# A change to a kernel

A Trainium2 kernel in raw Bass. Each change is traced through the code before it is run; then its result is given, and at the end why.

## The inputs

From the reference program:

~~~python
kernel_name = 'mk_pixart_resid_d1_seqx_r2_c351b1'
~~~

The reference program's inputs, by name, type and shape:

~~~text
x: float32 [8, 512, 512]
ctx_1024: float32 [8, 512, 512]
condB_pt: float32 [8]
_lenS2: int32 [8]
L0_xcond_W_a: float32 [512, 512]
L0_xcond_W_c: float32 [512, 1024]
L0_ffn_slot_init: float32 [64, 512]
L0_ffn_w1: float32 [1024, 256]
L0_ffn_b1: float32 [256]
L0_ffn_w2: float32 [256, 64]
L0_ffn_b2: float32 [64]
L0_ffn_tau: float32 [1]
L0_ffn_Wih: float32 [1536, 512]
L0_ffn_Whh: float32 [1536, 512]
L0_ffn_bih: float32 [1536]
L0_ffn_bhh: float32 [1536]
L0_ffn_wq: float32 [512, 128]
L0_ffn_bq: float32 [128]
L0_ffn_wk: float32 [512, 128]
L0_ffn_bk: float32 [128]
L0_ffn_wv: float32 [512, 512]
L0_ffn_bv: float32 [512]
L0_ffn_ln_g: float32 [512]
L0_ffn_ln_b: float32 [512]
L0_ffn_wvp: float32 [512, 512]
L0_ffn_bvp: float32 [512]
L0_ffn_wo: float32 [512, 512]
L0_ffn_bo: float32 [512]
~~~

## The kernel

This version passes the check below. Parts that the changes do not touch are left out, as marked.

~~~python
from contextlib import ExitStack
import concourse.bass as bass
from concourse import mybir
import numpy as np
F32, F32R, I32 = mybir.dt.float32, mybir.dt.float32r, mybir.dt.int32
ALU, ACT, AX = mybir.AluOpType, mybir.ActivationFunctionType, mybir.AxisListType
P = 128
NB, T, D = 8, 512, 512
KC = D // P
TPB = T // P
NT = NB * TPB
NPAIR = NB // 2
NS, TOPK = 64, 8
DQ, DH = D // 4, D // 2
HC = DH // P
GC = 3 * KC
REACH = 16.0
DEV = 128.0
WIN = 34
UNI, WS = WIN, WIN + 2
WG = 3
NG = -(-NB // WG)
# ... lines 23 to 30 stand in the diff
    return not is_int(v) or lo <= v < hi
def wait(eng, sem, value):
    if not is_int(value) or value > 0:
        eng.wait_ge(sem, value)
def wait_apart(eng, sem, value, aside):
    wait(eng, sem, value)
    if not is_int(value):
        eng.sem_inc(aside, 1)
def program(nc, d):
    ctx = ExitStack()
    ctx.enter_context(nc.allow_non_contiguous_dma(reason="a few hundred window positions, once"))
# ... lines 42 to 45 left out
    def place(name, shape, dt, where):
        size = int(np.prod(shape[1:])) * 4
        at = cursor[where]
        cursor[where] = -(-(at + size) // 32) * 32
        return nc.alloc_sbuf_tensor_at(name, shape, dt, offset=at)
# ... lines 51 to 65 stand in the diff
    region("b1", cursor["x"])
    WihT = place("WihT", [P, KC, 3 * D], F32, "b1")
    Wv = place("Wv", [P, KC, D], F32, "b1")
    Wq = place("Wq", [P, KC, DQ], F32, "b1")
# ... lines 70 to 74 left out
    xhT_hi = place("xhT_hi", [P, 2 * KC, T], F32R, "a2")
    xhT_lo = place("xhT_lo", [P, 2 * KC, T], F32R, "a2")
    region("early", a2_start)
    Wc2_raw = place("Wc2_raw", [P, KC, D], F32, "early")
    w1_raw = place("w1_raw", [P, KC, DH], F32, "early")
    w1b = place("w1b", [P, KC, DH], F32, "early")
# ... lines 81 to 94 stand in the diff
    xs = place("xs", [P, D], F32, "a2")
    h1T = place("h1T", [P, HC, T], F32, "a2")
    region("early2", cursor["a2"] - HC * T * 4)
    EW_hi = nc.alloc_sbuf_tensor_at("EW_hi", [WP, NG, D], F32R, offset=cursor["early2"] - NG * D * 4)
# ... lines 99 to 108 left out
    sc = place("sc", [P, NPAIR, P], F32, "b2")
    at = place("at", [P, NPAIR, P], F32, "b2")
    atT = place("atT", [P, NPAIR, P], F32, "b2")
    yn = place("yn", [P, 2, D], F32, "b2")
# ... lines 113 to 118 stand in the diff
    siT = place("siT", [P, KC, SLOTS], F32, "keep")
    ghT = place("ghT", [P, GC, NS], F32, "keep")
    Wp = place("Wp", [P, KC, D], F32, "keep")
    ident = place("ident", [P, P], F32, "keep")
    ones = place("ones", [P, P], F32, "keep")
    A2 = place("A2", [P, TPB, 2 * NS], F32, "keep")
    slotT = place("slotT", [P, KC, NS], F32, "keep")
# ... lines 126 to 132 stand in the diff
    neghalf, half = small("neghalf", 1), small("halfmask", 2)
    st1, mr1, ve1, nm1 = small("st1", 6), small("mr1", 2), small("ve1", 1), small("nm1", 1)
    st2, mr2, ve2 = small("st2", 6), small("mr2", 2), small("ve2", 1)
    negmax, e, esum, erec = small("negmax", 1), small("e", WS), small("esum", 1), small("erec", 1)
    stack = small("stack", WP)
# ... lines 138 to 147 stand in the diff
    lrow = early("lrow", TPB)
    pw, wast, wsi, wsf, widx = (early(n, NG, t) for n, t in
# ... lines 150 to 170 stand in the diff
    def S(name):
        if name not in sems:
            sems[name] = ctx.enter_context(nc.semaphore("s_" + name))
        return sems[name]
    def bc(ap, n, axis):
        shape = list(ap.shape)
        return ap.unsqueeze(axis).broadcast_to(shape[:axis] + [n] + shape[axis:])
    def mm3(pe, out, w_hi, w_lo, m_hi, m_lo, start, stop):
        pe.matmul(out, w_hi, m_hi, start=start, stop=False)
        pe.matmul(out, w_lo, m_hi, start=False, stop=False)
        return pe.matmul(out, w_hi, m_lo, start=False, stop=stop)
    x_v = d["x"].rearrange("(t p) n -> p t n", p=P)
    o_v = d["out"].rearrange("(t p) n -> p t n", p=P)
    def chunks(name, lo=0, n=KC):
        return d[name][lo * P:(lo + n) * P, :].rearrange("(c p) n -> p c n", p=P)
# ... lines 186 to 188 left out
        for dst, src in ((geo[0:WP, :], d["geo"]), (jrow[:, :], d["jrow"]), (prow[:, :], d["p"]),
                         (leni[:, :], d["len"])):
# ... lines 191 to 242 left out
    def _(pool):
# ... lines 244 to 247 left out
        pool.memset(A2[:, :, :], 0.0).then_inc(S("const"), 1)
        pool.wait_ge(S("zero"), 2)
        pool.affine_select(out=ident[:, :], in_=ident[:, :], compare_op=ALU.not_equal, fill=1.0, base=0,
                           pattern=[[-1, P]], channel_multiplier=1).then_inc(S("ident"), 1)
        pool.affine_select(out=half[:, 0:1], in_=half[:, 0:1], compare_op=ALU.is_gt, fill=0.0, base=NS,
                           pattern=[[0, 1]], channel_multiplier=-1).then_inc(S("half"), 1)
        pool.affine_select(out=half[:, 1:2], in_=half[:, 1:2], compare_op=ALU.is_ge, fill=0.0, base=-NS,
                           pattern=[[0, 1]], channel_multiplier=1).then_inc(S("half"), 1)
        pool.wait_ge(S("rowi"), 1)
# ... lines 257 to 262 stand in the diff
            pool.tensor_scalar(ve1[:, :], mr1[:, 1:2], EPS, None, ALU.add).then_inc(S("ve1"), 1)
            wait_apart(pool, S("ve1"), t + 1, S("aside_pool"))
            pool.tensor_tensor(mr1[:, 1:2], ve1[:, :], neghalf[:, :], ALU.pow).then_inc(S("rs1"), 1)
# ... lines 266 to 287 stand in the diff
            step(0, j)
# ... lines 289 to 296 stand in the diff
            pool.tensor_tensor(gd[:, c % 2, :].rearrange("p (b s) -> p b s", b=NB), bc(slotT[:, c, :], NB, 1),
                               gn[:, c % 2, :].rearrange("p (b s) -> p b s", b=NB), ALU.subtract).then_inc(S("gd"), 1)
        for g in range(NPAIR):
            pool.wait_ge(S("agb"), g + 1)
            pool.tensor_scalar(veb[:, :], mrb[:, 1:2], EPS, None, ALU.add).then_inc(S("veb"), 1)
            pool.wait_ge(S("veb"), g + 1)
            pool.tensor_tensor(mrb[:, 1:2], veb[:, :], neghalf[:, :], ALU.pow).then_inc(S("rsb"), 1)
# ... lines 304 to 306 left out
        def alpha_tiles(g):
            for i in range(2 * TPB):
                wait_apart(pool, S("oc"), 2 * TPB * g + i - 3, S("aside_pool"))
                par, q = i // TPB, i % TPB
# ... lines 311 to 316 left out
    def _(v):
        count = {}
        def link(ins, name):
            count[name] = count.get(name, 0) + 1
            ins.then_inc(S(name), 1)
            v.wait_ge(S(name), count[name])
# ... lines 323 to 347 left out
        link(v.tensor_reduce(anyv[:, :], r3(vlo[:, :])[:, :, 0:WIN], AX.X, ALU.max), "win")
        link(v.tensor_scalar(madd[:, :], vlo[:, :], 1.0, MASKED, ALU.subtract, ALU.mult), "win")
        link(v.memset(r3(madd)[:, :, UNI:WS], -MASKED), "win")
# ... lines 351 to 366 stand in the diff
        v.wait_ge(S("encWT"), KC)
        v.wait_ge(S("gall"), 1)
# ... lines 369 to 378 left out
        for c in range(KC):
            v.wait_ge(S("g_mm"), c + 1)
            src = banks[4 + c][:, 0:NB * WS]
            link(v.tensor_copy(G_hi[:, c, :], src), "g")
            v.tensor_tensor(G_lo[:, c, :], src, G_hi[:, c, :].bitcast(F32), ALU.subtract).then_inc(S("g_lo"), 1)
        v.wait_ge(S("gw"), 1)
        link(v.tensor_scalar(gw[0:WP, :], gw[0:WP, :], geo[0:WP, 1:2], None, ALU.max), "rt")
        for g in range(NG):
            v.wait_ge(S("ew_mm"), g + 1)
# ... lines 388 to 426 stand in the diff
                v.tensor_scalar(den[:, :], SI[:, KC * NS:(KC + 1) * NS], 1e-8, None, ALU.add).then_inc(S("den"), 1)
                v.wait_ge(S("den"), b + 1)
                v.reciprocal(den[:, :], den[:, :]).then_inc(S("rden"), 1)
# ... lines 430 to 448 stand in the diff
                v.wait_ge(S("rc"), s + 1)
                wait(v, S("at"), s)
                st = stack[:, :].rearrange("p (a n) -> p a n", a=3)
                v.tensor_scalar(st[:, 0, :].bitcast(F32R), e[:, :], erec[:, :], None, ALU.mult).then_inc(S("eh"), 1)
                v.tensor_scalar(st[:, 2, :].bitcast(F32R), e[:, :], erec[:, :], None, ALU.mult)
# ... lines 454 to 459 stand in the diff
                wait(v, S("h"), s + 2)
                v.bn_stats(st1[:, :], xin[:, j2, :]).then_inc(S("st1"), 1)
                wait_apart(v, S("st1"), s + 3, S("aside_v"))
                v.bn_aggr(mr1[:, :], st1[:, :]).then_inc(S("ag1"), 1)
            if live(s + 1):
# ... lines 465 to 470 stand in the diff
                v.reciprocal(krec[:, :], ksum[:, :]).then_inc(S("kr"), 1)
                v.wait_ge(S("kr"), k + 1)
                wait(v, S("si"), k - TPB + 1)
                v.tensor_scalar(A2[:, j, bass.ds(par * NS, NS)], kept[:, :], krec[:, :], None, ALU.mult).then_inc(S("a2"), 1)
                v.wait_ge(S("mr2all"), k + 1)
# ... lines 476 to 491 stand in the diff
            v.bn_stats(st1[:, :], xin[:, t, :]).then_inc(S("st1"), 1)
            v.wait_ge(S("st1"), t + 1)
            v.bn_aggr(mr1[:, :], st1[:, :]).then_inc(S("ag1"), 1)
        low_h(0)
        for it in range(3):
# ... lines 497 to 501 left out
        for it in range(NB - 1, NB + 3):
# ... lines 503 to 535 left out
        for g in range(NPAIR):
# ... lines 537 to 542 left out
            wait(v, S("ytr"), g - 1)
            v.tensor_scalar(yn[:, g % 2, :], yb[:, :], mrb[:, 0:1], mrb[:, 1:2], ALU.subtract, ALU.mult).then_inc(S("yn"), 1)
            v.wait_ge(S("yn"), g + 1)
        with v.Fori(0, NPAIR) as g:
            for i in range(2 * TPB):
                t = 2 * TPB * g + i
                v.wait_ge(S("oc"), t + 1)
# ... lines 550 to 566 stand in the diff
        act.wait_ge(S("gexp"), 1)
        act.mul(gall[:, :], gall[:, :], 1.0 / T).then_inc(S("gall"), 1)
        for c in range(KC):
            act.wait_ge(S("wp_mm"), c + 1)
            act.copy(Wp[:, c, :], banks[c][:, :]).then_inc(S("wp"), 1)
        def high_h(t):
            act.wait_ge(S("t1"), t + 1)
            act.copy(hT_hi[:, :, :], trH[:, :].rearrange("p (c n) -> p c n", c=KC)).then_inc(S("hh"), 1)
        def step(it, j):
# ... lines 576 to 585 stand in the diff
                dst = slice((j - 2) % TPB * P, (j - 2) % TPB * P + P)
# ... lines 587 to 616 stand in the diff
        high_h(0)
        for it in range(3):
# ... lines 619 to 623 left out
        for it in range(NB - 1, NB + 3):
            for j in range(TPB):
                step(it, j)
        for c in range(KC):
# ... lines 628 to 633 left out
            act.activation(gn[:, w, :], gn[:, w, :], ACT.Tanh, bias=bih[:, 2 * KC + c:2 * KC + c + 1]).then_inc(S("gn"), 1)
        for n, (dst, bias) in enumerate(((qT, bq), (kT, bk))):
            act.wait_ge(S("qk"), n + 1)
            act.activation(dst[:, :], banks[n][:, :], ACT.Identity, bias=bias[:, :]).then_inc(S("qkT"), 1)
        act.wait_ge(S("smx"), 1)
        for g in range(NPAIR):
            act.activation(at[:, g, :], sc[:, g, :], ACT.Exp, bias=nmax4[:, g:g + 1],
                           accum_out=asum4[:, g:g + 1]).then_inc(S("sex"), 1)
# ... lines 642 to 648 stand in the diff
                act.activation(ynT[:, g % 2, c, :], banks[g % 2][:, c * P:(c + 1) * P], ACT.Identity,
                               bias=lnb[:, c:c + 1], scale=lng[:, c:c + 1]).then_inc(S("ynT"), 1)
            act.wait_ge(S("sv_mm"), g + 1)
# ... lines 652 to 657 stand in the diff
            pe.wait_ge(S(f"encw{g}"), 16)
        for c in range(KC):
            for g in range(NG):
                last = pe.transpose(banks[c][:, g * WP:(g + 1) * WP], encw[:, g, c * P:(c + 1) * P], ident[0:WP, 0:WP])
            last.then_inc(S("encT"), 1)
# ... lines 663 to 665 left out
        with pe.If(f > 0):
            pe.sem_inc(S("u_read"), 1)
            with pe.Fori(0, NB * KC) as i:
                pe.wait_ge(S("u_in"), 16 * i + 16)
                pe.wait_ge(S("u_out"), i + 1)
                for l in range(TPB):
                    last = pe.matmul(banks[7][:, 0:1], encf[:, l, :], gall[:, bass.ds(l * NB + i // KC, 1)],
                                     start=l == 0, stop=l == TPB - 1)
                last.then_inc(S("u_mm"), 1)
                pe.wait_ge(S("u_mm"), i + 1)
                pe.sem_inc(S("u_read"), 1)
# ... lines 677 to 682 stand in the diff
                                 start=k == 0, stop=k == KC - 1)
            last.then_inc(S("g_mm"), 1)
        pe.wait_ge(S("in_wc1"), 16)
        for g in range(NG):
            for k in range(KC):
# ... lines 688 to 767 stand in the diff
                pe.wait_ge(S("xl"), TPB * (b + 1))
                wait(pe, S("ge"), HC * (b - 1) + o + 1)
                for c in range(KC):
                    last = mm3(pe, HB[o][:, :], w1_hi[:, c, o * P:(o + 1) * P], w1_lo[:, c, o * P:(o + 1) * P],
                               xhT_hi[:, bass.ds(par * KC + c, 1), :], xhT_lo[:, bass.ds(par * KC + c, 1), :],
                               c == 0, c == KC - 1)
                last.then_inc(S("w1"), 1)
# ... lines 775 to 799 stand in the diff
        with pe.Fori(3, NB - 1) as it:
            for j in range(TPB):
                step(it, j)
        for it in range(NB - 1, NB + 3):
            for j in range(TPB):
                step(it, j)
        pe.wait_ge(S("siv"), NB)
        pe.wait_ge(S("te"), NT)
        for c in range(KC):
            for gate in range(3):
                bank = banks[3 * (c % 2) + gate]
# ... lines 811 to 881 left out
def kernel(x, ctx_1024, condB_pt, _lenS2, L0_xcond_W_a, L0_xcond_W_c, L0_ffn_slot_init, L0_ffn_w1, L0_ffn_b1,
# ... lines 883 to 889 left out
    def columns(a):
        return _np.asarray(a).reshape(-1, P).T
    def row(a):
        return _np.asarray(a).reshape(1, -1)
    def turned(a):
        return _np.asarray(a).T
    rows = _np.arange(WP)
    batch = _np.minimum(WG * _np.arange(NG)[None, :] + (rows // WS)[:, None], NB - 1)
    geo = _np.concatenate([(rows % WS)[:, None], (rows % WS == UNI)[:, None], T * batch], axis=1)
    half = _np.arange(P) // NS
    data = {
# ... lines 901 to 912 stand in the diff
    }
    nc = _bacc.Bacc("TRN2", target_bir_lowering=False, num_devices=1)
# ... lines 915 to 923 left out
~~~

## The check

Each version is built for the chip and then run in the instruction-level simulator with its race detector on. The run must end, and the outputs must be finite and agree with the reference within bounds. A version can fail by a data race, a semaphore race, a deadlock, NaN or inf, wrong values, a read of memory that it has not written, or a refusal by the build. The simulator fills memory that was never written with NaN and refuses most reads of bytes that still belong to an earlier tile.

## Change 1, to the kernel above

~~~diff
--- before.py
+++ after.py
@@ -23,8 +23,11 @@
 WP = WG * WS
 MASKED = 1.0e9
 EPS = 1e-5
+VECS = (("b1", HC), ("bih", GC), ("bhh", GC), ("bq", 1), ("bk", 1), ("ln_g", KC), ("ln_b", KC), ("bvp", KC))
 SLOTS = NB * NS
-LAG_TOPK, LAG_SI = 2 * TPB, 2 * TPB + 1
+LAG_BATCH = 2
+LAG_TOPK, LAG_SI = LAG_BATCH * TPB, LAG_BATCH * TPB + 1
+GATES_STEP, GATES_A = KC, 4
 def is_int(v):
     return isinstance(v, int)
 def live(v, lo=0, hi=NT):
@@ -51,15 +54,15 @@
     region("x", base)
     X = place("X", [P, NT * D], F32, "x")
     region("early_x", base + 4 * D * 4)
-    WhhT = place("WhhT", [P, KC, 3 * D], F32, "early_x")
+    WaT = place("WaT", [P, KC, D], F32, "early_x")
+    Wc1T = place("Wc1T", [P, KC, D], F32, "early_x")
     WvpT = place("WvpT", [P, KC, D], F32, "early_x")
     Wo = place("Wo", [P, KC, D], F32, "early_x")
-    WaT = place("WaT", [P, KC, D], F32, "early_x")
-    Wc1T = place("Wc1T", [P, KC, D], F32, "early_x")
+    WhhT = place("WhhT", [P, KC, 3 * D], F32, "early_x")
     assert cursor["early_x"] <= cursor["x"]
     region("a1", cursor["x"])
-    Wc2_hi = place("Wc2_hi", [P, KC, D], F32R, "a1")
-    Wc2_lo = place("Wc2_lo", [P, KC, D], F32R, "a1")
+    GW_hi = place("GW_hi", [P, KC, WS + D], F32R, "a1")
+    GW_lo = place("GW_lo", [P, KC, WS + D], F32R, "a1")
     EW3 = place("EW3", [WP, NB, D], F32R, "a1")
     G_hi = place("G_hi", [P, KC, NB * WS], F32R, "a1")
     G_lo = place("G_lo", [P, KC, NB * WS], F32R, "a1")
@@ -81,14 +84,13 @@
     encw = place("encw", [WP, NG, D], F32, "early")
     encWT = place("encWT", [P, KC, NG * WP], F32, "early")
     encf = place("encf", [P, TPB, P], F32, "early")
-    bor = place("bor", [1, D], F32, "early")
     w2_raw = place("w2_raw", [P, HC, NS], F32, "early")
     assert cursor["early"] <= cursor["a2"]
     w1_hi = place("w1_hi", [P, KC, DH], F32R, "a2")
     w1_lo = place("w1_lo", [P, KC, DH], F32R, "a2")
     hT_hi = place("hT_hi", [P, KC, P], F32R, "a2")
     hT_lo = place("hT_lo", [P, KC, P], F32R, "a2")
-    hn = place("hn", [P, 2, D], F32, "a2")
+    hn = place("hn", [P, D], F32, "a2")
     xin = place("xin", [P, TPB, D], F32, "a2")
     th = place("th", [P, D], F32, "a2")
     xh = place("xh", [P, D], F32, "a2")
@@ -113,6 +115,8 @@
     ynT = place("ynT", [P, 2, KC, P], F32, "b2")
     SV = place("SV", [P, NPAIR, D], F32, "b2")
     stage = place("stage", [P, 4, P], F32, "b2")
+    nmax4, asum4, arec4 = (place(n, [P, NPAIR], F32, "b2") for n in ("nmax4", "asum4", "arec4"))
+    stb, mrb, veb = (place(n, [P, w], F32, "b2") for n, w in (("stb", 6), ("mrb", 2), ("veb", 1)))
     assert cursor["b2"] <= persist_start
     region("keep", persist_start)
     alT = place("alT", [P, NPAIR * TPB, P], F32, "keep")
@@ -126,7 +130,7 @@
     w2s = place("w2s", [P, HC, NS], F32, "keep")
     mr2all = place("mr2all", [P, 2 * NT], F32, "keep")
     rows = place("rows", [P, D], F32, "keep")
-    madd, b2s = rows[0:1, 0:NB * WS], rows[0:1, NB * WS:NB * WS + NS]
+    madd = rows[0:1, 0:NB * WS]
     bpr = rows[32:33, :]
     def small(name, cols, dt=F32, rows=P):
         return place(name, [rows, cols], dt, "keep")
@@ -138,10 +142,12 @@
     aTs = small("aTs", P, F32R)
     m8, negm8, kept, ek = small("m8", 8), small("negm8", 1), small("kept", NS), small("ek", NS)
     ksum, krec = small("ksum", 1), small("krec", 1)
+    b2s, lgs = small("b2s", NS), small("lgs", TPB * NS)
     den = small("den", NS)
-    b1, hb, slotmean, itau = small("b1", HC), small("hb", HC), small("slotmean", KC), small("itau", 1)
-    bih, bhh, brz = small("bih", GC), small("bhh", GC), small("brz", GC)
-    bq, bk, lng, lnb, bvp = small("bq", 1), small("bk", 1), small("lng", KC), small("lnb", KC), small("bvp", KC)
+    hb, slotmean, itau, brz = small("hb", HC), small("slotmean", KC), small("itau", 1), small("brz", GC)
+    vecs = small("vecs", sum(n for _, n in VECS))
+    starts = np.cumsum([0] + [n for _, n in VECS]).tolist()
+    b1, bih, bhh, bq, bk, lng, lnb, bvp = (vecs[:, a:a + n] for a, (_, n) in zip(starts, VECS))
     def early(name, cols, dt=F32, rows=P):
         return place(name, [rows, cols], dt, "early2")
     geo = early("geo", 2 + NG)
@@ -150,21 +156,23 @@
                                 (("pw", F32), ("wast", F32), ("wsi", I32), ("wsf", F32), ("widx", F32)))
     wcl, rowi, gw = early("wcl", NG), early("rowi", NG, I32), early("gw", NG)
     pall, gall = early("pall", NB), early("gall", TPB * NB)
-    b2r = early("b2r", NS, rows=1)
     jrow = early("jrow", WS, rows=1)
     prow, lenf, rast, rend, rsf, anyv = (early(n, NB, rows=1) for n in ("prow", "lenf", "rast", "rend", "rsf", "anyv"))
     leni, rsi, flag = early("leni", NB, I32, 1), early("rsi", NB, I32, 1), early("flag", 1, I32, 1)
     flagf = early("flagf", 1, rows=1)
     ridx, vlo = (early(n, NB * WS, rows=1) for n in ("ridx", "vlo"))
     assert cursor["early2"] <= persist_start
-    nmax4, asum4, arec4 = small("nmax4", NPAIR), small("asum4", NPAIR), small("arec4", NPAIR)
-    stb, mrb, veb = small("stb", 6), small("mrb", 2), small("veb", 1)
     assert cursor["keep"] <= nc.sbuf_usable_end, (cursor["keep"], nc.sbuf_usable_end)
     EW_lo = nc.alloc_sbuf_tensor_at("EW_lo", [WP, NG, D], F32R, offset=persist_start)
-    banks = [ctx.enter_context(nc.psum_tensor(f"bank{i}", [P, 512], F32)) for i in range(8)]
-    trH, trX, SA, OUT, H0, H1, LG, SI = banks
+    BANK = 512
+    psum = ctx.enter_context(nc.psum_tensor("psum", [P, 8 * BANK], F32))
+    banks = [psum[:, i * BANK:(i + 1) * BANK] for i in range(8)]
+    trH, trX, OA, OB, H0, H1, LG, SI = banks
     HB = (H0, H1)
-    ATC, ALC = 128, 256
+    HALF = D // 2
+    SC = BANK - HALF - WS
+    OUT = psum[:, 3 * BANK - HALF:3 * BANK + HALF]
+    ALC, ATC = TPB * NS, TPB * NS + P
     def tile_x(t):
         return X[:, bass.ds(t * D, D)]
     sems = {}
@@ -257,6 +265,10 @@
         for g in range(NG):
             pool.indirect_dma_start(encw[:, g, :], None, d["enc"],
                                     bass.IndirectOffsetOnAxis(ap=rowi[0:WP, g:g + 1], axis=0)).then_inc(S(f"encw{g}"), 16)
+        def keys(b):
+            at = bass.ds(b * WS, WS)
+            pool.tensor_copy(GW_hi[:, :, 0:WS], G_hi[:, :, at]).then_inc(S("keys"), 1)
+            pool.tensor_copy(GW_lo[:, :, 0:WS], G_lo[:, :, at]).then_inc(S("keys"), 1)
         def norm1(t, j):
             pool.wait_ge(S("ag1"), t + 1)
             wait_apart(pool, S("h"), t, S("aside_pool"))
@@ -266,22 +278,28 @@
             wait_apart(pool, S("rs1"), t + 1, S("aside_pool"))
             pool.tensor_scalar(nm1[:, :], mr1[:, 0:1], mr1[:, 1:2], -1.0, ALU.mult, ALU.mult).then_inc(S("nm1"), 1)
             pool.wait_ge(S("nm1"), t + 1)
-            wait_apart(pool, S("t1"), t - 1, S("aside_pool"))
-            pool.tensor_scalar(hn[:, j % 2, :], xin[:, j, :], mr1[:, 1:2], nm1[:, :],
+            wait_apart(pool, S("t1"), t, S("aside_pool"))
+            pool.tensor_scalar(hn[:, :], xin[:, j, :], mr1[:, 1:2], nm1[:, :],
                                ALU.mult, ALU.add).then_inc(S("h"), 1)
         def step(it, j):
             s = TPB * it + j
+            r = s - 1
+            if live(r):
+                wait_apart(pool, S("th"), r + 1, S("aside_pool"))
+                pool.tensor_tensor(tile_x(r), xin[:, (j - 1) % TPB, :], th[:, :], ALU.add).then_inc(S("x2"), 1)
+                wait_apart(pool, S("ag2"), r + 1, S("aside_pool"))
+                pool.tensor_scalar(ve2[:, :], mr2[:, 1:2], EPS, None, ALU.add).then_inc(S("ve2"), 1)
+                pool.wait_ge(S("ve2"), r + 1)
+                pool.tensor_tensor(mr2[:, 1:2], ve2[:, :], neghalf[:, :], ALU.pow).then_inc(S("rs2"), 1)
+                pool.wait_ge(S("rs2"), r + 1)
+                pool.tensor_copy(mr2all[:, bass.ds(2 * r, 2)], mr2[:, :]).then_inc(S("mr2all"), 1)
+            if j == TPB - 1 and live(it + 1, 0, NB):
+                wait_apart(pool, S("sc"), s + 1, S("aside_pool"))
+                keys(it + 1)
             if live(s + 2):
                 norm1(s + 2, (j + 2) % TPB)
-            if live(s):
-                wait_apart(pool, S("th"), s + 1, S("aside_pool"))
-                pool.tensor_tensor(tile_x(s), xin[:, j, :], th[:, :], ALU.add).then_inc(S("x2"), 1)
-                wait_apart(pool, S("ag2"), s + 1, S("aside_pool"))
-                pool.tensor_scalar(ve2[:, :], mr2[:, 1:2], EPS, None, ALU.add).then_inc(S("ve2"), 1)
-                pool.wait_ge(S("ve2"), s + 1)
-                pool.tensor_tensor(mr2[:, 1:2], ve2[:, :], neghalf[:, :], ALU.pow).then_inc(S("rs2"), 1)
-                pool.wait_ge(S("rs2"), s + 1)
-                pool.tensor_copy(mr2all[:, bass.ds(2 * s, 2)], mr2[:, :]).then_inc(S("mr2all"), 1)
+        pool.wait_ge(S("g_lo"), KC)
+        keys(0)
         norm1(0, 0)
         norm1(1, 1)
         for j in range(TPB):
@@ -289,8 +307,8 @@
         with pool.Fori(1, NB - 1) as it:
             for j in range(TPB):
                 step(it, j)
-        for j in range(TPB):
-            step(NB - 1, j)
+        for j in range(TPB + 1):
+            step(NB - 1 + j // TPB, j % TPB)
         for c in range(KC):
             pool.wait_ge(S("gn"), c + 1)
             pool.wait_ge(S("snt"), c - 1) if c > 1 else None
@@ -351,16 +369,23 @@
         link(v.tensor_scalar(r3(madd)[:, :, UNI:UNI + 1], bc(anyv[:, :], 1, 2), -MASKED, None, ALU.mult), "win")
         link(v.tensor_reduce(flagf[:, :], anyv[:, :], AX.X, ALU.add), "win")
         v.tensor_scalar(flag[:, :], flagf[:, :], -1.0, float(NB), ALU.mult, ALU.add).then_inc(S("flag"), 1)
-        v.wait_ge(S("in_misc"), 16 * 13)
+        v.wait_ge(S("in_misc"), 16 * 6)
         link(v.scalar_tensor_tensor(itau[:, :], itau[:, :], -1.0, itau[:, :], ALU.mult, ALU.max), "rt")
         link(v.tensor_scalar(itau[:, :], itau[:, :], 0.1, None, ALU.add), "rt")
         link(v.reciprocal(itau[:, :], itau[:, :]), "rt")
         link(v.tensor_scalar(w2s[:, :, :], w2_raw[:, :, :], itau[:, :], None, ALU.mult), "rt")
-        link(v.tensor_scalar(b2s[:, :], b2r[:, :], itau[0:1, :], None, ALU.mult), "rt")
+        link(v.tensor_scalar(b2s[:, :], b2s[:, :], itau[:, :], None, ALU.mult), "rt")
         link(v.tensor_reduce(slotmean[:, :], slotT[:, :, :], AX.X, ALU.add), "rt")
         v.tensor_scalar(slotmean[:, :], slotmean[:, :], 1.0 / NS, None, ALU.mult).then_inc(S("slotmean"), 1)
         link(v.tensor_tensor(brz[:, 0:2 * KC], bih[:, 0:2 * KC], bhh[:, 0:2 * KC], ALU.add), "rt")
         link(v.tensor_copy(brz[:, 2 * KC:], bhh[:, 2 * KC:]), "rt")
+        v.wait_ge(S("hb_mm"), 1)
+        v.tensor_tensor(hb[:, :], banks[6][:, 0:HC], b1[:, :], ALU.add).then_inc(S("hb"), 1)
+        v.wait_ge(S("bp_mm"), 1)
+        v.tensor_tensor(bpr, banks[7][32:33, :], bpr, ALU.add).then_inc(S("bp"), 1)
+        v.wait_ge(S("in_wc2"), 16)
+        link(v.tensor_copy(GW_hi[:, :, WS:], Wc2_raw[:, :, :]), "split")
+        link(v.tensor_tensor(GW_lo[:, :, WS:], Wc2_raw[:, :, :], GW_hi[:, :, WS:].bitcast(F32), ALU.subtract), "split")
         for c in range(KC):
             v.wait_ge(S("encT"), c + 1)
             v.tensor_copy(encWT[:, c, :], banks[c][:, 0:NG * WP]).then_inc(S("encWT"), 1)
@@ -388,39 +413,50 @@
             link(v.tensor_scalar(EW_hi[:, g, :], banks[g][0:WP, :], gw[0:WP, g:g + 1], None, ALU.mult), "ew")
             link(v.scalar_tensor_tensor(EW_lo[:, g, :], banks[g][0:WP, :], gw[0:WP, g:g + 1],
                                         EW_hi[:, g, :].bitcast(F32), ALU.mult, ALU.subtract), "ew")
-        v.wait_ge(S("in_wc2"), 16)
-        link(v.tensor_copy(Wc2_hi[:, :, :], Wc2_raw[:, :, :]), "split")
-        link(v.tensor_tensor(Wc2_lo[:, :, :], Wc2_raw[:, :, :], Wc2_hi[:, :, :].bitcast(F32), ALU.subtract), "split")
-        v.wait_ge(S("in_w1"), 32)
+        v.wait_ge(S("in_w1"), 16)
         link(v.tensor_copy(w1_hi[:, :, :], w1_raw[:, :, :]), "split")
         link(v.tensor_tensor(w1_lo[:, :, :], w1_raw[:, :, :], w1_hi[:, :, :].bitcast(F32), ALU.subtract), "split")
-        v.wait_ge(S("gh_mm"), 1)
-        g3 = lambda a, n: a.rearrange("p (j s) -> p j s", s=NS)
-        v.tensor_tensor(ghT[:, 0:8, :], g3(banks[4][:, :], 8), bc(brz[:, 0:8], NS, 2), ALU.add).then_inc(S("gh"), 1)
-        link(v.tensor_tensor(ghT[:, 8:12, :], g3(banks[5][:, 0:256], 4), bc(brz[:, 8:12], NS, 2), ALU.add), "rt")
-        v.tensor_scalar(ghT[:, 8:12, :], ghT[:, 8:12, :], 0.5, None, ALU.mult).then_inc(S("gh"), 1)
-        v.wait_ge(S("hb_mm"), 1)
-        v.tensor_tensor(hb[:, :], banks[6][:, 0:HC], b1[:, :], ALU.add).then_inc(S("hb"), 1)
-        v.wait_ge(S("bp_mm"), 1)
-        v.tensor_copy(bpr[:, :], banks[7][32:33, :]).then_inc(S("bp"), 1)
-        def stats1(t, j):
-            v.wait_ge(S(f"x_in{j}"), 16 * ((t // TPB) if is_int(t) else None) + 16) if is_int(t) else None
-            wait(v, S("h"), t)
-            v.bn_stats(st1[:, :], xin[:, j, :]).then_inc(S("st1"), 1)
-            v.wait_ge(S("st1"), t + 1)
-            v.bn_aggr(mr1[:, :], st1[:, :]).then_inc(S("ag1"), 1)
+        g3 = lambda a: a.rearrange("p (j s) -> p j s", s=NS)
+        def extras(s):
+            if s == GATES_STEP + GATES_A:
+                v.wait_ge(S("gh_mm"), GATES_A)
+                v.tensor_tensor(ghT[:, 0:8, :], g3(SI[:, :]), bc(brz[:, 0:8], NS, 2), ALU.add).then_inc(S("gh"), 1)
+            if s == GATES_STEP + GATES_A + 1:
+                v.wait_ge(S("gh_mm"), GATES_A + 1)
+                link(v.tensor_tensor(ghT[:, 8:12, :], g3(SI[:, 0:256]), bc(brz[:, 8:12], NS, 2), ALU.add), "rt")
+                v.tensor_scalar(ghT[:, 8:12, :], ghT[:, 8:12, :], 0.5, None, ALU.mult).then_inc(S("gh"), 1)
         def low_h(t):
             v.wait_ge(S("hh"), t + 1)
             v.tensor_tensor(hT_lo[:, :, :], trH[:, :].rearrange("p (c n) -> p c n", c=KC),
                             hT_hi[:, :, :].bitcast(F32), ALU.subtract).then_inc(S("hl"), 1)
         def step(it, j):
             s = TPB * it + j
-            par = (it % 2) if is_int(it) else it % 2
+            par = it % 2
             par_x = (it if j >= 2 else it + 1) % 2
-            k = s - LAG_TOPK
+            k, r = s - LAG_TOPK, s - 1
+            if is_int(s):
+                extras(s)
+            if live(k):
+                if j == 0:
+                    v.wait_ge(S("lg"), it - 1)
+                    v.wait_ge(S("as"), s if not is_int(s) else min(s, NT))
+                    wait(v, S("ek"), k)
+                    v.tensor_tensor(g3(lgs[:, :]), g3(LG[:, 0:TPB * NS]), bc(b2s[:, :], TPB, 1), ALU.add).then_inc(S("lgs"), 1)
+                    wait_apart(v, S("lgs"), it - 1, S("aside_v"))
+                lg = lgs[:, j * NS:(j + 1) * NS]
+                v.max(m8[:, :], lg).then_inc(S("m8"), 1)
+                v.wait_ge(S("m8"), k + 1)
+                v.tensor_scalar(negm8[:, :], m8[:, 0:1], -1.0, None, ALU.mult).then_inc(S("nm8"), 1)
+                v.match_replace(kept[:, :], m8[:, :], lg, -3.0e38).then_inc(S("mr"), 1)
+            if live(r):
+                v.wait_ge(S("x2"), r + 1)
+                v.bn_stats(st2[:, :], tile_x(r)).then_inc(S("st2"), 1)
+                v.wait_ge(S("st2"), r + 1)
+                wait_apart(v, S("mr2all"), r, S("aside_v"))
+                v.bn_aggr(mr2[:, :], st2[:, :]).then_inc(S("ag2"), 1)
             if live(s):
                 v.wait_ge(S("sc"), s + 1)
-                v.tensor_reduce(negmax[:, :], SA[:, 0:WS], AX.X, ALU.max, negate=True).then_inc(S("mx"), 1)
+                v.tensor_reduce(negmax[:, :], OA[:, SC:SC + WS], AX.X, ALU.max, negate=True).then_inc(S("mx"), 1)
             if j == 1 and live(it - 3, 0, NB):
                 b = it - 3
                 v.wait_ge(S("si"), TPB * (b + 1))
@@ -430,19 +466,6 @@
                 v.wait_ge(S("rden"), b + 1)
                 v.tensor_tensor(siT[:, :, bass.ds(b * NS, NS)], SI[:, 0:KC * NS].rearrange("p (c n) -> p c n", c=KC),
                                 bc(den[:, :], KC, 1), ALU.mult).then_inc(S("siv"), 1)
-            if live(s - 2):
-                v.wait_ge(S("xh"), s - 1)
-                dst = slice((j - 2) % TPB * P, (j - 2) % TPB * P + P)
-                v.tensor_tensor(xhT_lo[:, bass.ds(par_x * KC, KC), dst], trX[:, :].rearrange("p (c n) -> p c n", c=KC),
-                                xhT_hi[:, bass.ds(par_x * KC, KC), dst].bitcast(F32), ALU.subtract).then_inc(S("xl"), 1)
-            if live(k):
-                lg = LG[:, j * NS:(j + 1) * NS]
-                v.wait_ge(S("lg"), it - 1)
-                wait_apart(v, S("ek"), k, S("aside_v"))
-                v.max(m8[:, :], lg).then_inc(S("m8"), 1)
-                v.wait_ge(S("m8"), k + 1)
-                v.tensor_scalar(negm8[:, :], m8[:, 0:1], -1.0, None, ALU.mult).then_inc(S("nm8"), 1)
-                v.match_replace(kept[:, :], m8[:, :], lg, -3.0e38).then_inc(S("mr"), 1)
             if live(s):
                 v.wait_ge(S("ex"), s + 1)
                 v.reciprocal(erec[:, :], esum[:, :]).then_inc(S("rc"), 1)
@@ -454,6 +477,16 @@
                 v.wait_ge(S("eh"), s + 1)
                 v.scalar_tensor_tensor(st[:, 1, :], e[:, :], erec[:, :], st[:, 0, :], ALU.mult,
                                        ALU.subtract).then_inc(S("al"), 1)
+            if live(s - 2):
+                v.wait_ge(S("xh"), s - 1)
+                dst = slice((j - 2) % TPB * P, (j - 2) % TPB * P + P)
+                v.tensor_tensor(xhT_lo[:, bass.ds(par_x * KC, KC), dst], trX[:, :].rearrange("p (c n) -> p c n", c=KC),
+                                xhT_hi[:, bass.ds(par_x * KC, KC), dst].bitcast(F32), ALU.subtract).then_inc(S("xl"), 1)
+            if live(r):
+                v.wait_ge(S("rs2"), r + 1)
+                wait(v, S("t2"), r)
+                v.tensor_scalar(xh[:, :], tile_x(r),
+                                mr2[:, 0:1], mr2[:, 1:2], ALU.subtract, ALU.mult).then_inc(S("xn"), 1)
             if live(s + 2):
                 j2 = (j + 2) % TPB
                 v.wait_ge(S(f"x_in{j2}"), 16 * (it + (j + 2) // TPB) + 16)
@@ -465,6 +498,7 @@
                 low_h(s + 1)
             if live(k):
                 v.wait_ge(S("ek"), k + 1)
+                v.wait_ge(S("mr"), k + 1)
                 v.scalar_tensor_tensor(kept[:, :], kept[:, :], -2.9e38, ek[:, :], ALU.is_lt, ALU.mult,
                                        accum_out=ksum[:, :]).then_inc(S("ea"), 1)
                 v.wait_ge(S("ea"), k + 1)
@@ -476,16 +510,6 @@
                 wait(v, S("si"), k)
                 v.tensor_scalar(xs[:, :], tile_x(k), mr2all[:, bass.ds(2 * k, 1)], mr2all[:, bass.ds(2 * k + 1, 1)],
                                 ALU.subtract, ALU.mult).then_inc(S("xs"), 1)
-            if live(s):
-                v.wait_ge(S("x2"), s + 1)
-                v.bn_stats(st2[:, :], tile_x(s)).then_inc(S("st2"), 1)
-                v.wait_ge(S("st2"), s + 1)
-                wait_apart(v, S("mr2all"), s, S("aside_v"))
-                v.bn_aggr(mr2[:, :], st2[:, :]).then_inc(S("ag2"), 1)
-                v.wait_ge(S("rs2"), s + 1)
-                wait(v, S("t2"), s)
-                v.tensor_scalar(xh[:, :], tile_x(s),
-                                mr2[:, 0:1], mr2[:, 1:2], ALU.subtract, ALU.mult).then_inc(S("xn"), 1)
         for t in range(2):
             v.wait_ge(S(f"x_in{t}"), 16)
             wait(v, S("h"), t)
@@ -550,17 +574,15 @@
                 v.tensor_tensor(tile_x(t), tile_x(t), banks[i % 4][:, :], ALU.add).then_inc(S("o"), 1)
     @block.scalar
     def _(act):
-        for dst, src in ((slotT[:, :, :], chunks("slotT")), (w2_raw[:, :, :], chunks("w2", 0, HC)),
-                         (b1[:, :], d["b1"]), (b2r[:, :], d["b2"]), (itau[:, :], d["tau"].broadcast_to([P, 1])),
-                         (bih[:, :], d["bih"]), (bhh[:, :], d["bhh"]), (bq[:, :], d["bq"]), (bk[:, :], d["bk"]),
-                         (lng[:, :], d["ln_g"]), (lnb[:, :], d["ln_b"]), (bvp[:, :], d["bvp"]),
-                         (bor[:, :], d["bo"])):
-            act.dma_start(dst, src).then_inc(S("in_misc"), 16)
-        act.dma_start(w1_raw[:, :, :], chunks("w1")).then_inc(S("in_w1"), 16)
-        act.dma_start(w1b[:, :, :], chunks("w1", KC)).then_inc(S("in_w1"), 16)
-        act.dma_start(WhhT[:, :, :], chunks("WhhT")).then_inc(S("in_whh"), 16)
         act.dma_start(WvpT[:, :, :], chunks("WvpT")).then_inc(S("in_wvp"), 16)
         act.dma_start(Wo[:, :, :], chunks("wo")).then_inc(S("in_wo"), 16)
+        for dst, src in ((slotT[:, :, :], chunks("slotT")), (w2_raw[:, :, :], chunks("w2", 0, HC)),
+                         (vecs[:, :], d["vecs"]), (b2s[:, :], d["b2"].broadcast_to([P, NS])), (itau[:, :], d["tau"].broadcast_to([P, 1])),
+                         (bpr, d["bo"])):
+            act.dma_start(dst, src).then_inc(S("in_misc"), 16)
+        act.dma_start(w1b[:, :, :], chunks("w1", KC)).then_inc(S("in_w1b"), 16)
+        act.dma_start(w1_raw[:, :, :], chunks("w1")).then_inc(S("in_w1"), 16)
+        act.dma_start(WhhT[:, :, :], chunks("WhhT")).then_inc(S("in_whh"), 16)
         act.wait_ge(S("dist"), 2)
         act.activation(gw[0:WP, :], wcl[0:WP, :], ACT.Exp, scale=-1.0 / DEV).then_inc(S("gw"), 1)
         act.activation(gall[:, :], gall[:, :], ACT.Exp, scale=-1.0 / DEV).then_inc(S("gexp"), 1)
@@ -576,10 +598,16 @@
             s = TPB * it + j
             par_x = (it if j >= 2 else it + 1) % 2
             k, m = s - LAG_TOPK, s - LAG_SI
+            if j == 3 and live(it - 1, 0, NB):
+                b = it - 1
+                for o in range(HC):
+                    act.wait_ge(S("w1"), HC * b + o + 1)
+                    wait(act, S("lg"), b)
+                    act.activation(h1T[:, o, :], HB[o][:, :], ACT.Gelu, bias=hb[:, o:o + 1]).then_inc(S("ge"), 1)
             if live(s):
                 act.wait_ge(S("mx"), s + 1)
                 wait(act, S("al"), s)
-                act.activation(e[:, :], SA[:, 0:WS], ACT.Exp, bias=negmax[:, :], accum_out=esum[:, :]).then_inc(S("ex"), 1)
+                act.activation(e[:, :], OA[:, SC:SC + WS], ACT.Exp, bias=negmax[:, :], accum_out=esum[:, :]).then_inc(S("ex"), 1)
             if live(s - 2):
                 act.wait_ge(S("t2"), s - 1)
                 wait(act, S("w1"), HC * (it - (2 if j >= 2 else 3) + 1))
@@ -587,30 +615,20 @@
                 act.copy(xhT_hi[:, bass.ds(par_x * KC, KC), dst],
                          trX[:, :].rearrange("p (c n) -> p c n", c=KC)).then_inc(S("xh"), 1)
             if live(k):
-                act.wait_ge(S("mr"), k + 1)
                 act.wait_ge(S("nm8"), k + 1)
                 wait(act, S("ea"), k)
-                act.activation(ek[:, :], LG[:, j * NS:(j + 1) * NS], ACT.Exp, bias=negm8[:, :]).then_inc(S("ek"), 1)
-            if j == 3 and live(it - 1, 0, NB):
-                b = it - 1
-                for o in range(HC):
-                    act.wait_ge(S("w1"), HC * b + o + 1)
-                    wait(act, S("lg"), b)
-                    act.activation(h1T[:, o, :], HB[o][:, :], ACT.Gelu, bias=hb[:, o:o + 1]).then_inc(S("ge"), 1)
-            if live(s):
-                act.wait_ge(S("at"), s + 1)
-                if live(m):
-                    act.wait_ge(S("tt"), m + 1)
-                wait(act, S("cx"), s)
-                act.copy(aTs[0:WP, :], SA[0:WP, ATC:ATC + P]).then_inc(S("as"), 1)
+                act.activation(ek[:, :], lgs[:, j * NS:(j + 1) * NS], ACT.Exp, bias=negm8[:, :]).then_inc(S("ek"), 1)
+            if live(s + 1):
+                high_h(s + 1)
             if live(m):
                 act.wait_ge(S("tt"), m + 1)
                 b = it - 3 if j == 0 else it - 2
                 dst = (b // 2) * TPB + (j - 1) % TPB
-                act.copy(alT[:, bass.ds(dst, 1), :], bc(SA[:, ALC:ALC + P], 1, 1)).then_inc(S("te"), 1)
-            if live(s + 1):
-                high_h(s + 1)
+                act.copy(alT[:, bass.ds(dst, 1), :], bc(LG[:, ALC:ALC + P], 1, 1)).then_inc(S("te"), 1)
             if live(s):
+                act.wait_ge(S("at"), s + 1)
+                wait(act, S("cx"), s)
+                act.copy(aTs[0:WP, :], LG[0:WP, ATC:ATC + P]).then_inc(S("as"), 1)
                 act.wait_ge(S("cx"), s + 1)
                 wait(act, S("x2"), s)
                 act.activation(th[:, :], OUT[:, :], ACT.Tanh).then_inc(S("th"), 1)
@@ -642,7 +660,7 @@
         for g in range(NPAIR):
             act.wait_ge(S("v"), g + 1)
             act.copy(V[:, g, :], banks[4 + g][:, :]).then_inc(S("vs"), 1)
-        act.wait_ge(S("in_misc"), 16 * 13)
+        act.wait_ge(S("in_misc"), 16 * 6)
         for g in range(NPAIR):
             act.wait_ge(S("ytr"), g + 1)
             for c in range(KC):
@@ -652,6 +670,24 @@
             act.copy(SV[:, g, :], banks[2 + g % 2][:, :]).then_inc(S("sv"), 1)
     @block.tensor
     def _(pe):
+        pe.wait_ge(S("in_wvp"), 16)
+        pe.wait_ge(S("in_wo"), 16)
+        for c in range(KC):
+            for k in range(KC):
+                last = pe.matmul(banks[c][:, :], WvpT[:, k, c * P:(c + 1) * P], Wo[:, k, :], start=k == 0, stop=k == KC - 1)
+            last.then_inc(S("wp_mm"), 1)
+        pe.wait_ge(S("in_misc"), 16 * 6)
+        for k in range(KC):
+            last = pe.matmul(banks[7][32:33, :], bvp[:, k:k + 1], Wo[:, k, :], start=k == 0, stop=k == KC - 1)
+        last.then_inc(S("bp_mm"), 1)
+        pe.wait_ge(S("in_w1b"), 16)
+        pe.wait_ge(S("slotmean"), 1)
+        for o in range(HC):
+            for k in range(KC):
+                last = pe.matmul(banks[6][:, o:o + 1], w1b[:, k, o * P:(o + 1) * P], slotmean[:, k:k + 1],
+                                 start=k == 0, stop=k == KC - 1)
+        last.then_inc(S("hb_mm"), 1)
+        pe.wait_ge(S("wp"), KC)
         pe.wait_ge(S("ident"), 1)
         pe.wait_ge(S("const"), 3)
         for g in range(NG):
@@ -677,6 +713,8 @@
         pe.wait_ge(S("u_done"), 1)
         pe.wait_ge(S("encWT"), KC)
         pe.wait_ge(S("in_wa"), 16)
+        pe.wait_ge(S("hb"), 1)
+        pe.wait_ge(S("bp"), 1)
         for c in range(KC):
             for k in range(KC):
                 last = pe.matmul(banks[4 + c][:, 0:NB * WS], WaT[:, k, c * P:(c + 1) * P], encWT[:, k, 0:NB * WS],
@@ -688,80 +726,53 @@
                 last = pe.matmul(banks[g][0:WP, :], encWT[:, k, g * WP:(g + 1) * WP], Wc1T[:, k, :],
                                  start=k == 0, stop=k == KC - 1)
             last.then_inc(S("ew_mm"), 1)
-        pe.wait_ge(S("in_misc"), 16 * 13)
-        pe.wait_ge(S("in_whh"), 16)
-        pe.wait_ge(S("g_lo"), KC)
-        for j in range(GC):
-            for k in range(KC):
-                last = pe.matmul(banks[4 + j // 8][:, j % 8 * NS:(j % 8 + 1) * NS], WhhT[:, k, j * P:(j + 1) * P],
-                                 slotT[:, k, :], start=k == 0, stop=k == KC - 1)
-        last.then_inc(S("gh_mm"), 1)
-        pe.wait_ge(S("in_w1"), 32)
-        pe.wait_ge(S("slotmean"), 1)
-        for o in range(HC):
-            for k in range(KC):
-                last = pe.matmul(banks[6][:, o:o + 1], w1b[:, k, o * P:(o + 1) * P], slotmean[:, k:k + 1],
-                                 start=k == 0, stop=k == KC - 1)
-        last.then_inc(S("hb_mm"), 1)
-        pe.wait_ge(S("in_wo"), 16)
-        pe.wait_ge(S("in_wvp"), 16)
-        for k in range(KC):
-            pe.matmul(banks[7][32:33, :], bvp[:, k:k + 1], Wo[:, k, :], start=k == 0, stop=False)
-        pe.matmul(banks[7][32:33, :], ones[0:1, 0:1], bor[:, :], start=False, stop=True).then_inc(S("bp_mm"), 1)
-        pe.wait_ge(S("ew"), 2 * NG)
-        for c in range(KC):
-            for k in range(KC):
-                last = pe.matmul(banks[c][:, :], WvpT[:, k, c * P:(c + 1) * P], Wo[:, k, :], start=k == 0, stop=k == KC - 1)
-            last.then_inc(S("wp_mm"), 1)
-        def transpose_h(t, j):
+        def extras(s):
+            if GATES_STEP <= s <= GATES_STEP + GATES_A:
+                i = s - GATES_STEP
+                if i == 0:
+                    pe.wait_ge(S("in_whh"), 16)
+                n = 2 * KC // GATES_A if i < GATES_A else KC
+                if i == GATES_A:
+                    pe.wait_ge(S("gh"), 1)
+                for g in range(n):
+                    j = (i * n if i < GATES_A else 2 * KC) + g
+                    at = j * NS % BANK
+                    for k in range(KC):
+                        last = pe.matmul(SI[:, at:at + NS], WhhT[:, k, j * P:(j + 1) * P], slotT[:, k, :],
+                                         start=k == 0, stop=k == KC - 1)
+                last.then_inc(S("gh_mm"), 1)
+        def transpose_h(t):
             pe.wait_ge(S("h"), t + 1)
             wait(pe, S("hl"), t)
             for c in range(KC):
-                last = pe.transpose(trH[:, c * P:(c + 1) * P], hn[:, j % 2, c * P:(c + 1) * P], ident[:, :])
+                last = pe.transpose(trH[:, c * P:(c + 1) * P], hn[:, c * P:(c + 1) * P], ident[:, :])
             last.then_inc(S("t1"), 1)
         def step(it, j):
             s = TPB * it + j
             m = s - LAG_SI
             if live(s):
                 pe.wait_ge(S("hl"), s + 1)
-                wait(pe, S("as"), s)
-                if live(m - 1):
-                    pe.wait_ge(S("te"), m)
+                wait(pe, S("th"), s)
+                if j == 0:
+                    pe.wait_ge(S("keys"), 2 * it + 2)
                 for c in range(KC):
-                    gh = G_hi[:, c, bass.ds(it * WS, WIN)]
-                    gl = G_lo[:, c, bass.ds(it * WS, WIN)]
-                    mm3(pe, SA[:, 0:WIN], hT_hi[:, c, :], hT_lo[:, c, :], gh, gl, c == 0, c == KC - 1)
-                pe.matmul(SA[:, 0:WS], ones[0:1, :], madd[:, bass.ds(it * WS, WS)], start=False, stop=True,
+                    mm3(pe, OA[:, SC:], hT_hi[:, c, :], hT_lo[:, c, :], GW_hi[:, c, 0:WS + HALF], GW_lo[:, c, 0:WS + HALF],
+                        c == 0, c == KC - 1)
+                pe.matmul(OA[:, SC:SC + WS], ones[0:1, :], madd[:, bass.ds(it * WS, WS)], start=False, stop=True,
                           skip_group_check=True).then_inc(S("sc"), 1)
-                wait(pe, S("th"), s)
                 for c in range(KC):
-                    mm3(pe, OUT[:, :], hT_hi[:, c, :], hT_lo[:, c, :], Wc2_hi[:, c, :], Wc2_lo[:, c, :], c == 0, False)
-                pe.wait_ge(S("al"), s + 1)
-                pe.transpose(SA[0:WP, ATC:ATC + P], stack[:, :], ident[:, :]).then_inc(S("at"), 1)
+                    mm3(pe, OB[:, 0:HALF], hT_hi[:, c, :], hT_lo[:, c, :], GW_hi[:, c, WS + HALF:], GW_lo[:, c, WS + HALF:],
+                        c == 0, c == KC - 1)
             if live(m):
                 pe.wait_ge(S("a2"), m + 1)
-                if not live(s):
-                    wait(pe, S("te"), m)
-                pe.transpose(SA[:, ALC:ALC + P], A2[:, (j - 1) % TPB, :], ident[:, :]).then_inc(S("tt"), 1)
+                wait(pe, S("te"), m)
+                if j == 0:
+                    wait(pe, S("lgs"), it - 1 if not is_int(it) else min(it - 1, NB))
+                pe.transpose(LG[:, ALC:ALC + P], A2[:, (j - 1) % TPB, :], ident[:, :]).then_inc(S("tt"), 1)
             if live(s + 1):
-                transpose_h(s + 1, (j + 1) % TPB)
-            if live(m):
-                q = (j - 1) % TPB
-                b = it - 3 if j == 0 else it - 2
-                pe.wait_ge(S("xs"), m + 1)
-                if q == 0:
-                    wait(pe, S("siv"), b)
-                al = A2[:, q, bass.ds(b * 1 % 2 * NS if is_int(b) else (it + (1 if j == 0 else 0)) % 2 * NS, NS)]
-                for c in range(KC):
-                    pe.matmul(SI[:, c * NS:(c + 1) * NS], xs[:, c * P:(c + 1) * P], al,
-                              start=q == 0 and c == 0, stop=q == TPB - 1, skip_group_check=True)
-                pe.matmul(SI[:, KC * NS:(KC + 1) * NS], ones[:, :], al, start=False, stop=q == TPB - 1,
-                          skip_group_check=True).then_inc(S("si"), 1)
-            if live(s):
-                pe.wait_ge(S("as"), s + 1)
-                if is_int(s) and s == 0:
-                    pe.wait_ge(S("ew3"), 16 * WG * 3)
-                pe.matmul(OUT[:, :], aTs[0:WP, :], EW3[0:WP, bass.ds(it, 1), :], start=False, stop=True).then_inc(S("cx"), 1)
+                transpose_h(s + 1)
+            if is_int(s):
+                extras(s)
             if j in (1, 2) and live(it - 1, 0, NB):
                 b, o = it - 1, j - 1
                 par = (it + 1) % 2
@@ -775,25 +786,52 @@
             if j == 3 and live(it - 1, 0, NB):
                 b = it - 1
                 pe.wait_ge(S("ge"), HC * (b + 1))
-                wait(pe, S("ek"), TPB * b)
+                wait(pe, S("lgs"), b)
+                if live(m):
+                    pe.wait_ge(S("te"), m + 1)
                 for q in range(TPB):
                     out = LG[:, q * NS:(q + 1) * NS]
-                    pe.matmul(out, ones[0:1, :], b2s[:, :], start=True, stop=False)
                     for o in range(HC):
-                        last = pe.matmul(out, h1T[:, o, q * P:(q + 1) * P], w2s[:, o, :], start=False, stop=o == HC - 1)
+                        last = pe.matmul(out, h1T[:, o, q * P:(q + 1) * P], w2s[:, o, :], start=o == 0, stop=o == HC - 1)
                 last.then_inc(S("lg"), 1)
+            if live(s):
+                pe.wait_ge(S("al"), s + 1)
+                if live(m):
+                    pe.wait_ge(S("te"), m + 1)
+                elif is_int(s) and TPB * LAG_BATCH <= s:
+                    wait(pe, S("lgs"), it - 1)
+                pe.transpose(LG[0:WP, ATC:ATC + P], stack[:, :], ident[:, :]).then_inc(S("at"), 1)
             if live(s - 1):
                 pe.wait_ge(S("xn"), s)
                 wait(pe, S("xl"), s - 1)
                 for c in range(KC):
                     last = pe.transpose(trX[:, c * P:(c + 1) * P], xh[:, c * P:(c + 1) * P], ident[:, :])
                 last.then_inc(S("t2"), 1)
+            if live(s):
+                pe.wait_ge(S("as"), s + 1)
+                if is_int(s) and s == 0:
+                    pe.wait_ge(S("ew3"), 16 * WG * 3)
+                for n, out in enumerate((OA[:, BANK - HALF:], OB[:, 0:HALF])):
+                    last = pe.matmul(out, aTs[0:WP, :], EW3[0:WP, bass.ds(it, 1), n * HALF:(n + 1) * HALF], start=False,
+                                     stop=True, skip_group_check=True)
+                last.then_inc(S("cx"), 1)
+            if live(m):
+                q = (j - 1) % TPB
+                b = it - 3 if j == 0 else it - 2
+                pe.wait_ge(S("xs"), m + 1)
+                if is_int(m) and m == 0:
+                    pe.wait_ge(S("gh"), 2)
+                if q == 0:
+                    wait(pe, S("siv"), b)
+                al = A2[:, q, bass.ds(b % 2 * NS if is_int(b) else (it + (1 if j == 0 else 0)) % 2 * NS, NS)]
+                for c in range(KC):
+                    pe.matmul(SI[:, c * NS:(c + 1) * NS], xs[:, c * P:(c + 1) * P], al,
+                              start=q == 0 and c == 0, stop=q == TPB - 1, skip_group_check=True)
+                pe.matmul(SI[:, KC * NS:(KC + 1) * NS], ones[:, :], al, start=False, stop=q == TPB - 1,
+                          skip_group_check=True).then_inc(S("si"), 1)
         pe.wait_ge(S("split"), 4)
         pe.wait_ge(S("hb"), 1)
-        pe.wait_ge(S("wp"), KC)
-        pe.wait_ge(S("bp"), 1)
-        pe.wait_ge(S("gh"), 2)
-        transpose_h(0, 0)
+        transpose_h(0)
         for it in range(3):
             for j in range(TPB):
                 step(it, j)
@@ -901,12 +939,12 @@
         "x": _np.asarray(x).reshape(NB * T, D), "enc": _np.asarray(ctx_1024).reshape(NB * T, D),
         "p": row(condB_pt), "len": row(_lenS2),
         "WaT": turned(L0_xcond_W_a), "WcT": turned(L0_xcond_W_c),
-        "slotT": turned(L0_ffn_slot_init), "w1": L0_ffn_w1, "b1": columns(L0_ffn_b1), "w2": L0_ffn_w2,
-        "b2": row(L0_ffn_b2), "tau": row(L0_ffn_tau), "WihT": turned(L0_ffn_Wih), "WhhT": turned(L0_ffn_Whh),
-        "bih": columns(L0_ffn_bih), "bhh": columns(L0_ffn_bhh), "wq": L0_ffn_wq, "bq": columns(L0_ffn_bq),
-        "wk": L0_ffn_wk, "bk": columns(L0_ffn_bk), "wv": L0_ffn_wv, "bv": row(L0_ffn_bv),
-        "ln_g": columns(L0_ffn_ln_g), "ln_b": columns(L0_ffn_ln_b), "WvpT": turned(L0_ffn_wvp),
-        "bvp": columns(L0_ffn_bvp), "wo": L0_ffn_wo, "bo": row(L0_ffn_bo),
+        "slotT": turned(L0_ffn_slot_init), "w1": L0_ffn_w1, "w2": L0_ffn_w2, "b2": row(L0_ffn_b2),
+        "tau": row(L0_ffn_tau), "WihT": turned(L0_ffn_Wih), "WhhT": turned(L0_ffn_Whh), "wq": L0_ffn_wq,
+        "wk": L0_ffn_wk, "wv": L0_ffn_wv, "bv": row(L0_ffn_bv), "WvpT": turned(L0_ffn_wvp), "wo": L0_ffn_wo,
+        "bo": row(L0_ffn_bo),
+        "vecs": _np.concatenate([columns(a) for a in (L0_ffn_b1, L0_ffn_bih, L0_ffn_bhh, L0_ffn_bq, L0_ffn_bk,
+                                                      L0_ffn_ln_g, L0_ffn_ln_b, L0_ffn_bvp)], axis=1),
         "geo": geo.astype(_np.float32), "jrow": _np.arange(WS, dtype=_np.float32)[None, :],
         "lrow": _np.arange(T, dtype=_np.float32).reshape(TPB, P).T,
         "blockmask": _np.where(half[:, None] == half[None, :], _np.float32(0), _np.float32(-1e30)),
~~~

### Trace

1. Hunks in order.
- Constants: `VECS`, `LAG_BATCH=2` (lags stay 8 and 9), `GATES_STEP=4`, `GATES_A=4`.
- SBUF: `early_x` reordered, `WhhT` last; `Wc2_*` become `GW_*` [P,4,548]; `bor`, `b2r` gone; `hn` single; `nmax4`..`veb` move to b2; `b2s` [P,64], `lgs` [P,256], `vecs` new.
- PSUM: one tensor; OA is bank 2, OB bank 3, `SC=220`, OUT spans 1280:1792; LG (bank 6) gains ALC 256:384 and ATC 384:512.
- Pool: `keys`, stage r=s-1 first, one extra step.
- Vector: `in_misc` 96, `hb`/`bp`/split earlier, `extras`, `lgs`, reordered step.
- Scalar: DMA order, `in_w1b`, Gelu first, `ek` reads `lgs`, copies from LG.
- PE: wp/bp/hb matmuls first, gate matmuls into SI at steps 4 to 8, step reordered.
- Host: `vecs`.

2. SBUF. `early_x`: 8192 + 4×8192 + 24576 = 65536, equal to X's 32×2048; the assert holds. `WhhT` starts at byte 40960, tile 20. Does Pool overwrite it before PE reads it at steps 4 to 8? `tile_x(20)` needs `th` 21, behind `cx` of step 20. Closed. `WaT` lies under tiles 4 to 7, whose writes need `th` 5, behind all PE setup. GW adds 1152 bytes, `hn` frees 2048, keep grows about 1.2 KiB; `base` and `persist_start` are left out, so no total can be formed. The sync engine's loads of x and `EW3` are left out as well.

3. DMA counts. `in_misc` has six DMAs, waits are 96; `in_w1` has one, wait 16. `bpr` is loaded from `bo`, and the vector add sits behind `in_misc` 96 and `bp_mm`. Its one SBUF input and the output start at partition 32.

4. Setup banks. PE writes banks 0-3 (wp), 7, 6, then `pe.wait_ge(S("wp"), KC)` precedes the encw transposes. Scalar reaches the `Wp` copies after `gexp`, which needs only `dist`; no cycle through PE. Inside `pe.If(f > 0)` PE writes `banks[7][:, 0:1]` with no wait on `bp` of its own. Vector increments `bp` before it copies `encWT`; the consumer of the loop (`u_out`, lines 369-378) follows `v.wait_ge(S("encWT"), KC)`. How `u_out` gets its first increment is left out. `g_mm` into banks 4-7 waits `hb` and `bp`. The removed `pe.wait_ge(S("ew"), 2 * NG)` guarded banks 0-2; `split` 4 now comes from the `w1` split, issued after the linked `ew` waits, so `transpose_h(0)` is covered.

5. `keys`. `keys(0)` waits `g_lo` 4. It writes columns 0:36, the split writes 36 onward. `keys(it+1)` waits `sc` s+1, whose increment sits on the matmul after the readers; the Trainium skill, "TensorE: Matmul & The Clock Gate", says matmuls start and end in program order. PE waits `keys` 2·it+2: 2 at it=0, 16 at it=7, and eight calls give 16. The OB matmuls read only columns 292 onward.

6. OA and OB. Scores and first half form one output of 292 columns, 220:512, inside bank 2. Readers of the scores are vector (`mx`) and scalar (`ex`); the matmuls running then go to bank 3. The `cx` matmul into bank 2 waits `as` s+1, behind `at`, `al`, `ex`. The next step's writes wait `th` s. The accumulate with `start=False` finds bits set by each bank's own `start` group. Overwriting `hT_hi`: `high_h(s+1)` waits `t1` s+2, issued after the OB matmuls.

7. Bank 6. Bits: logits groups run q by q, each complete before the next `start`. Accesses per step:
- `tt` (ALC write) at s waits `te` m. The last ATC read is `as` of s-1; PE waited `as` s in the step before. At j==0 it waits `lgs` it-1.
- Logits at j==3 wait `lgs` b and `te` m+1; ATC read of s-1 is done as above.
- `at` waits `te` m+1, which at j==0 is behind `tt` and so behind `lgs`. At s=8, m=-1, the `elif` waits `lgs` 1.
- Vector's `lgs` read at j==0 waits `lg` it-1 and `as` s; `te` of s-1 precedes `as` of s-1 on scalar, and PE waited it before `at`. At it=9 (s=36): `as` 32 was met at step 31. Scalar reads ALC for `te` at s=35 (m=26) after `tt`; PE's logits at it=8, j=3 wait `te` m+1=27 before `lg` 8, so `lg` 8 orders it. `lgs` reaches 8; `min(it-1, NB)` at it=10 gives 8.
No bank 6 pair is left open.

8. `lgs`, `kept`, `m8`. Rewrite of `lgs` waits `ek` k. Scalar reads it after `nm8` k+1, behind the `lgs` wait. `negm8` rewrite at j≠0 lost its `ek` wait, but the previous step's `v.wait_ge(S("ek"), k + 1)` covers it. `m8` rewrite follows `mr`. `kept` is rewritten by `match_replace(k+1)` after `a2`(k) read it, on the same engine, with no wait on `a2`; the waits between include `mr2all`, `si` k, `m8`. In the old order `sc` and `lg` waits lay between as well, but the `m8` wait stood before `match_replace` there too, so the relation is unchanged in kind: the `m8` k+2 increment sits on `v.max`, a later instruction of the same FIFO queue than `a2`(k), and the wait on it covers `a2`(k).

9. SI extras. Steps 4-7 write columns 0:512 in pairs of 64, step 8 waits `gh` 1, then writes 0:256. Vector waits `gh_mm` 4 at s=8, 5 at s=9; first `si` (m=0, s=9) waits `gh` 2. Cycle? Vector step 8 `extras` needs PE step 7 extras, which need `h` 9 and `hl` 8, from vector step 6. Vector step 9 needs PE step 8 extras, behind `transpose_h(9)`: `h` 10 comes from Pool step 7, `ag1` from vector step 7. No cycle.

10. Main loop, s=12 (r=11, k=4, m=3).
- Vector `lgs` waits `as` 12, from scalar step 11, needing `at` of step 11, which needs vector `al` of step 11. Earlier.
- Vector `x2` 12 comes from Pool step 12, needing `th` 12 from step 11; `cx` of step 11 precedes PE's `xs` wait. Fine.
- PE `transpose_h(13)` needs `h` 14 from Pool step 11, `hl` 13 from vector step 11. Scalar `high_h(13)` then `te`, `as`.
- PE `t2` needs `xn` 12 from vector step 12, after `al`; that needs `xh` 11, from scalar step 12 after `ex`, with `t2` 11 from step 11; `rs2` 12 from Pool after `ag2`.
- Pool `norm1(14)` waits `t1` 14 (PE step 12, before `al`) and `ag1` 15 (vector step 12). Single `hn` is guarded by `t1` t.
- j==3 Gelu first: `w1` comes from PE steps j=1,2, whose `xl` 4(b+1) is produced at vector step 4it+1 after `al`; PE's `w1` wait at j=1 stands before `al` wait, and vector's `al` needs only `sc`, `ex`, `at` s. Its `xh` needs `t2` s-1, from the previous step. No cycle.

11. Pool hazards. `th` rewrite waits `x2` s. `mr2` rewrite waits `mr2all` r; `xn`(r-1) read precedes on vector, and `x2` r+1 lies behind `t2`? PE issues `t2` before `cx`, so `th`, `x2` r+1 follow `xn` r. Closed. `xin` slot (j-1) is now read one step later; the reload guard is in left-out lines. Tile s+2 uses slot (j+2), read last as tile s-2 at Pool step s-1, ahead of vector's need. The last step r=31 runs at Pool's extra trip; `x2` reaches 32.

12. Weighing. No printed line gives a certain fault. Possible ones: the `banks[7]` write inside `pe.If`, only if the branch runs; build acceptance of the two-bank Tanh read and 292-column outputs; space. The riskiest new access is vector's read of LG beside the ALC and ATC transposes, closed by `wait(pe, S("lgs"), ...)` and `v.wait_ge(S("as"), ...)`. The forecast is a pass, with a data race as the likeliest alternative.

Verdict before the run: it passes the check (chance of passing: 62 in 100).

### Result

The version passed the check.

## Why change 1 passed

A near version failed with a data race:

~~~text
PsumBankConflict: PSUM bank conflict (core 0): DVE READ(psum) and the earlier PE WRITE(psum) both use PSUM bank 6, partitions 0-31, and nothing orders them: the earlier instruction is PE instruction #414 and engine DVE is only synchronized with PE instructions through #413.
Prior Instruction I-3554 :  PE Matmult wait:S[s_al]>=8 out=[dt.float32@psum_set+3456:[[4096, 108], [1, 128]]] in=[dt.float32@ident_111_set:[[128, 128], [1, 128]], dt.float32@stack_131_set:[[108, 128], [1, 108]]] start_tensor_calc=True stop_tensor_calc=True is_transpose=True tile_size=(128, 128) tile_position=(0, 0)  update:S[s_at]++1
[cut]
~~~

From that version to this one:

~~~diff
--- before.py
+++ after.py
@@ -440,4 +440,5 @@
                 if j == 0:
                     v.wait_ge(S("lg"), it - 1)
+                    v.wait_ge(S("as"), s if not is_int(s) else min(s, NT))
                     wait(v, S("ek"), k)
                     v.tensor_tensor(g3(lgs[:, :]), g3(LG[:, 0:TPB * NS]), bc(b2s[:, :], TPB, 1), ALU.add).then_inc(S("lgs"), 1)
~~~

The change moves the ATC and ALC transposes into bank 6 beside the logits and adds a vector read of `LG[:, 0:TPB * NS]` at j==0. The deciding rule comes from the Trainium skill, "PSUM — Partial Sum Buffer": two engines on one bank × quadrant collide even on disjoint columns, here 0:256 against 384:512.

The first read is at s=8. Its wait `lg` 1 covers PE only through the logits of step 7. The next PE instruction is `pe.transpose(LG[0:WP, ATC:ATC + P], stack[:, :], ident[:, :])`, which waits on `al` 8. The message matches: I-3554 carries `wait:S[s_al]>=8`, has 108 output partitions (`WP`), starts at offset 3456 = 6×512+384 and updates `s_at`. It is PE instruction #414, while DVE was synchronized through #413. The DVE instruction is cut from the message; it is the `lgs` add, the only vector read of bank 6 in `step` and the read that the added wait precedes.

`v.wait_ge(S("as"), s if not is_int(s) else min(s, NT))` closes the gap. `as` 8 comes from the scalar copy of step 7, behind `act.wait_ge(S("at"), s + 1)`, so both the transpose and that read of bank 6 are finished. Later PE writes wait on `lgs`. The earlier kernel kept these transposes in `SA`, another bank. By the skill, the near version could collide on a chip; not run.

The trace in hindsight. The forecast was right, by the right cause: step 7 decided it, and step 12 named the `as` wait.

Step 2 is false at "keep grows about 1.2 KiB": `b2s`, `lgs` and `vecs` add 256 + 1024 + 160 bytes, while the eight separate vectors (320 bytes with padding) and the six tensors moved to b2 (192 bytes) leave, a net 928 bytes. Step 10 is false at "vector's `al` needs only `sc`, `ex`, `at` s": the waits on `x2`, `mr2all` and, at j==1, `si` also stand before it on the vector queue. None of them depends on PE's `w1` matmuls of that step, so no cycle follows.

Step 8 closed the `kept` rewrite on "unchanged in kind" and on the `m8` wait, which covers `a2`(k); the pass shows only that the detector raised nothing. Steps 2, 4 and 11 rested on left-out lines. The result settles space, the two-bank Tanh read and the 292-column outputs for the build; it does not show whether the `pe.If` branch ran.

To carry over. When a change packs several PE outputs into one PSUM bank and adds a reader on another engine, list every PE write to that bank issued after the instruction that the reader's semaphore signals, disjoint columns included, and find the wait that orders each.
